# Layer-0 weight table kept once on 32 partitions, loaded from the scalar queue, with its identity add and the building of the mixing matrices moved into the main loop

A Trainium2 kernel in raw Bass, reviewed for correctness before it was run.

## The reference

~~~python
import numpy as np
import jax
import jax.numpy as jnp
def _softmax(x, axis=-1):
    return jax.nn.softmax(x, axis=axis)
def _gelu(x):
    return jax.nn.gelu(x, approximate=True)
def _silu(x):
    return jax.nn.silu(x)
def _sigmoid(x):
    return jax.nn.sigmoid(x)
def _layernorm(x, axis=-1, eps=1e-05):
    m = jnp.mean(x, axis=axis, keepdims=True)
    v = jnp.var(x, axis=axis, keepdims=True)
    return (x - m) / jnp.sqrt(v + eps)
def _scatter_add(tgt, idx, src, axis=0):
    return tgt.at[idx].add(src)
def _segment_sum(src, seg, n):
    return jax.ops.segment_sum(src, seg, n)
kernel_name = 'mk_cond_resid_d2_seqx_r8_648957'
def setup_inputs(seed: int=0):
    np.random.seed(seed)
    _w = jnp.asarray
    def _rec_inputs():
        import jax
        import jax.numpy as jnp
        _rk = jax.random.key(seed)
        x = -7.109e-05 + 0.9999 * jax.random.normal(jax.random.fold_in(_rk, 1), (64, 32, 512), jnp.float32)
        _lenS = 32 - jax.random.randint(jax.random.fold_in(_rk, 7), (64,), 0, max(1, 32 // 4) + 1, jnp.int32)
        _lenS2 = 32 - jax.random.randint(jax.random.fold_in(_rk, 8), (64,), 0, max(1, 32 // 4) + 1, jnp.int32)
        itok_B_0_15 = jax.random.randint(jax.random.fold_in(_rk, 11), (64,), 0, 16, jnp.int32)
        itok_B_0_23 = jax.random.randint(jax.random.fold_in(_rk, 12), (64,), 0, 24, jnp.int32)
        return (x, itok_B_0_15, itok_B_0_23)
    x, itok_B_0_15, itok_B_0_23 = _rec_inputs()
    def _L0_cond_setup():
        import jax, jax.numpy as jnp
        import numpy as np
        B, C, T = (64, 32, 512)
        S, D = (16, 32)
        key = jax.random.key(seed)
        k1, k2, k3 = jax.random.split(key, 3)
        x = jax.random.normal(k1, (B, C, T), dtype=jnp.float32)
        condition = jax.random.randint(k2, (B,), 0, S, dtype=jnp.int64)
        bound = float(np.sqrt(6.0 / C))
        weights = jax.random.uniform(k3, (S, C, D), dtype=jnp.float32, minval=-bound, maxval=bound)
        return {'x': x, 'condition': condition, 'weights': weights}
    _L0_cond_all = _L0_cond_setup()
    _L0_cond_in = {k: v for k, v in _L0_cond_all.items() if k in ('weights',)}
    del _L0_cond_all
    def _L1_cond_setup():
        import jax, jax.numpy as jnp
        import numpy as np
        R = 16
        ALPHA = 32
        SCALING = ALPHA / R
        SLOTS = 32
        IN_F = 512
        OUT_F = 512
        B, T = (8, 128)
        key = jax.random.key(seed)
        k1, k2, k3, k4, k5, k6 = jax.random.split(key, 6)
        x = jax.random.normal(k1, (B, T, IN_F), dtype=jnp.float32)
        adapter_mapping = jax.random.randint(k2, (B,), 0, SLOTS, dtype=jnp.int32)
        W = jax.random.normal(k3, (OUT_F, IN_F), dtype=jnp.float32) * 0.02
        b = jax.random.normal(k4, (OUT_F,), dtype=jnp.float32) * 0.02
        lora_As = jax.random.normal(k5, (SLOTS, IN_F, R), dtype=jnp.float32) * 0.02
        lora_Bs = jax.random.normal(k6, (SLOTS, R, OUT_F), dtype=jnp.float32) * 0.02
        return {'x': x, 'adapter_mapping': adapter_mapping, 'W': W, 'b': b, 'lora_As': lora_As, 'lora_Bs': lora_Bs}
    _L1_cond_all = _L1_cond_setup()
    _L1_cond_in = {k: v for k, v in _L1_cond_all.items() if k in ('W', 'b', 'lora_As', 'lora_Bs')}
    del _L1_cond_all
    return {'x': x, 'itok_B_0_15': itok_B_0_15, 'itok_B_0_23': itok_B_0_23, 'L0_cond_weights': _L0_cond_in['weights'], 'L1_cond_W': _L1_cond_in['W'], 'L1_cond_b': _L1_cond_in['b'], 'L1_cond_lora_As': _L1_cond_in['lora_As'], 'L1_cond_lora_Bs': _L1_cond_in['lora_Bs']}
def reference(x, itok_B_0_15, itok_B_0_23, L0_cond_weights, L1_cond_W, L1_cond_b, L1_cond_lora_As, L1_cond_lora_Bs):
    import jax
    import jax.numpy as jnp
    def _L0_cond_ref(x, condition, weights):
        import jax, jax.numpy as jnp
        import numpy as np
        B, C, T = (64, 32, 512)
        S, D = (16, 32)
        W = weights[condition]
        return jnp.einsum('bct,bcd->bdt', x, W)
    def _L1_cond_ref(x, adapter_mapping, W, b, lora_As, lora_Bs):
        import jax, jax.numpy as jnp
        import numpy as np
        R = 16
        ALPHA = 32
        SCALING = ALPHA / R
        SLOTS = 32
        IN_F = 512
        OUT_F = 512
        B, T = (8, 128)
        base_out = jnp.einsum('bti,oi->bto', x, W) + b
        A = lora_As[adapter_mapping]
        Bm = lora_Bs[adapter_mapping]
        lora_h = jnp.einsum('bti,bir->btr', x, A)
        lora_out = jnp.einsum('btr,bro->bto', lora_h, Bm)
        return base_out + lora_out * SCALING
    x = x + _L0_cond_ref(x, itok_B_0_15, L0_cond_weights)
    x = x + _L1_cond_ref(x, itok_B_0_23, L1_cond_W, L1_cond_b, L1_cond_lora_As, L1_cond_lora_Bs)
    return x
_drawn_inputs = setup_inputs
def setup_inputs(seed=0):
    import zlib
    import numpy as np
    out = dict(_drawn_inputs(seed))
    spreads = {}
    factors = {'L1_cond_b': 5.712}
    for name, (base, spread) in spreads.items():
        noise = np.random.default_rng([zlib.crc32(name.encode()), seed]).standard_normal(out[name].shape)
        drawn = base * np.exp(spread * noise) if base else spread * noise
        out[name] = jnp.asarray(drawn.astype(out[name].dtype))
    for name, factor in factors.items():
        out[name] = (out[name] * factor).astype(out[name].dtype)
    return out
~~~

## The kernel before

This version passed the check below.

~~~python
from contextlib import ExitStack
import concourse.bass as bass
from concourse import mybir
F32 = mybir.dt.float32
F32R = mybir.dt.float32r
BF16 = mybir.dt.bfloat16
I32 = mybir.dt.int32
U32 = mybir.dt.uint32
ALU = mybir.AluOpType
P = 128
ALPHA = 32
def lora_residual_program(nc, xt, ids_row, ids_of_p, w0, wt, bias, lora_a, lora_b, out):
    TILES, _, KC, _ = xt.shape
    S0, C = w0.shape[1], w0.shape[2]
    SLOTS, _, _, R = lora_a.shape
    T = KC * P
    O = wt.shape[2]
    J = P // C
    B = TILES * J
    SCALING = float(ALPHA // R)
    WARM_UP = 12
    NX = 3
    HALF = O // 2
    HJ = J // 2
    AC = HJ * R
    NW = AC + HALF
    WROW = AC + HALF + 2 * AC
    A_AT = (0, AC + HALF)
    MOV = (0, AC)
    H_PS = (0, HALF)
    Z_PS = (AC, 0)
    LAST = TILES - 1
    assert C == 32 and 2 * R == 32 and J == 4 and O == T == 512 and TILES % 2 == 0
    out_rows = out.rearrange("b c t -> (b c) t")
    with ExitStack() as ctx:
        def sb(name, shape, dt):
            return ctx.enter_context(nc.sbuf_tensor(name, shape, dt))
        def sem(name):
            return ctx.enter_context(nc.semaphore(name))
        ident = sb("ident", [P, P], F32)
        ident_c = sb("ident_c", [P, C], F32)
        own_mask = sb("own_mask", [P, P], F32)
        zeros = sb("zeros", [P, P], BF16)
        ids_sb = sb("ids_sb", [1, 2 * B], I32)
        ids_p_sb = sb("ids_p_sb", [P, TILES + 1], I32)
        r_of_p = sb("r_of_p", [P, 1], F32)
        b_index = sb("b_index", [P, TILES], U32)
        b_index_slot = [sb(f"b_index_slot{s}", [P, 1], U32) for s in range(2)]
        w0_raw = sb("w0_raw", [P, S0, C], F32)
        m_raw = [sb(f"m_raw{s}", [P, P], F32) for s in range(2)]
        m_hi = [sb(f"m_hi{s}", [P, P], F32R) for s in range(2)]
        m_lo = [sb(f"m_lo{s}", [P, P], F32R) for s in range(2)]
        w_raw = sb("w_raw", [P, KC, O], F32)
        wa = sb("wa", [P, KC, 2, 2, WROW], F32R)
        a_raw = [sb(f"a_raw{s}", [P, J, KC, R], F32) for s in range(2)]
        bias_sb = sb("bias_sb", [P, O], F32)
        b_raw = [sb(f"b_raw{s}", [P, O], F32) for s in range(2)]
        b_hi = [sb(f"b_hi{s}", [P, O], F32R) for s in range(2)]
        b_lo = [sb(f"b_lo{s}", [P, O], F32R) for s in range(2)]
        x_raw = [sb(f"x_raw{n}", [P, KC, P], F32) for n in range(NX)]
        x_hi = [sb(f"x_hi{s}", [P, KC, P], F32R) for s in range(2)]
        x_lo = [sb(f"x_lo{s}", [P, KC, P], F32R) for s in range(2)]
        h_split = [sb(f"h_split{s}", [P, J, 2, R], F32R) for s in range(2)]
        ht_sb = [sb(f"ht_sb{s}", [P, P], F32R) for s in range(2)]
        z_hi = [sb(f"z_hi{s}", [P, O], F32R) for s in range(2)]
        z_lo = [sb(f"z_lo{s}", [P, O], F32R) for s in range(2)]
        y_sb = [sb(f"y_sb{s}", [P, O], F32) for s in range(2)]
        z_ps = [ctx.enter_context(nc.psum_tensor(f"z_ps{s}", [P, 2, 512], F32)) for s in range(2)]
        y_ps = [ctx.enter_context(nc.psum_tensor(f"y_ps{s}", [P, 512], F32)) for s in range(2)]
        y_last = ctx.enter_context(nc.psum_tensor("y_last", [P, 512], F32))
        ht_ps = ctx.enter_context(nc.psum_tensor("ht_ps", [P, 512], F32))
        ids_loaded = sem("ids_loaded")
        ids_p_loaded = sem("ids_p_loaded")
        w0_loaded = sem("w0_loaded")
        bias_loaded = sem("bias_loaded")
        w_loaded = [sem(f"w_loaded{k}") for k in range(KC)]
        x_loaded = [sem(f"x_loaded{n}") for n in range(NX)]
        a_loaded = [sem(f"a_loaded{s}") for s in range(2)]
        b_gathered = [sem(f"b_gathered{s}") for s in range(2)]
        y_stored = [sem(f"y_stored{s}") for s in range(2)]
        zeros_ready = sem("zeros_ready")
        ident_zero = sem("ident_zero")
        ident_ready = sem("ident_ready")
        mask_zero = sem("mask_zero")
        mask_ready = sem("mask_ready")
        m_zero = sem("m_zero")
        r_ready = sem("r_ready")
        b_index_ready = sem("b_index_ready")
        b_index_copied = sem("b_index_copied")
        w0_plus_i = sem("w0_plus_i")
        m_raw_ready = sem("m_raw_ready")
        m_hi_ready = sem("m_hi_ready")
        w_plus_i = sem("w_plus_i")
        w_hi_ready = sem("w_hi_ready")
        w_ready = sem("w_ready")
        x_hi_ready = sem("x_hi_ready")
        x_ready = sem("x_ready")
        a_hi_ready = sem("a_hi_ready")
        a_ready = sem("a_ready")
        b_hi_ready = sem("b_hi_ready")
        b_ready = sem("b_ready")
        m_ready = sem("m_ready")
        main_done = sem("main_done")
        h_hi_ready = sem("h_hi_ready")
        h_ready = sem("h_ready")
        ht_computed = sem("ht_computed")
        ht_ready = sem("ht_ready")
        lora_done = sem("lora_done")
        z_hi_ready = sem("z_hi_ready")
        z_ready = sem("z_ready")
        y_computed = sem("y_computed")
        y_ready = sem("y_ready")
        block = ctx.enter_context(nc.Block())
        def cols(half):
            return slice(half * HALF, (half + 1) * HALF)
        def a_half(u, half):
            return a_raw[u % 2][:, half * HJ:(half + 1) * HJ, :, :].rearrange("p j k r -> p k j r")
        def a_place(u, half, lo):
            row, at = (0, A_AT[1] + half * AC) if u == LAST else (half, A_AT[u % 2])
            return wa[:, :, lo, row, at:at + AC].rearrange("p k (j r) -> p k j r", j=HJ)
        def h_of(u):
            if u == 0:
                return z_ps[0][:, 0, NW:NW + 2 * AC].rearrange("p (a j r) -> p a j r", a=2, j=HJ)
            if u == LAST:
                return z_ps[1][:, 0, HALF:HALF + 2 * AC].rearrange("p (a j r) -> p a j r", a=2, j=HJ)
            at = H_PS[u % 2]
            return z_ps[u % 2][:, :, at:at + AC].rearrange("p a (j r) -> p a j r", j=HJ)
        def h_part(u, e):
            return h_split[u % 2][:, :, e, :].rearrange("p (a j) r -> p a j r", a=2)
        def z_of(u, half):
            return z_ps[u % 2][:, half, Z_PS[u % 2]:Z_PS[u % 2] + HALF]
        def w_place(k, lo):
            return wa[:, k, lo, :, AC:AC + HALF]
        def w_whole(k):
            return w_raw[:, k, :].rearrange("p (a o) -> p a o", a=2)
        @block.sync
        def _(sp):
            adapters = [sp.alloc_register(f"adapter{j}") for j in range(J)]
            def load_w(k):
                sp.dma_start(w_raw[:, k, :], wt[:, k, :]).then_inc(w_loaded[k], 16)
            def load_x(u):
                if u >= NX:
                    sp.wait_ge(x_ready, u - NX + 1)
                sp.dma_start(x_raw[u % NX][:, :, :], xt[u]).then_inc(x_loaded[u % NX], 16)
            def load_a(u):
                if u >= 2:
                    sp.wait_ge(a_ready, 2 * (u - 1))
                sp.load(adapters, ids_sb[0:1, u * J:(u + 1) * J])
                for j in range(J):
                    slot = sp.snap(adapters[j], min_val=0, max_val=SLOTS - 1)
                    sp.dma_start(a_raw[u % 2][:, j:j + 1, :, :].rearrange("p j k r -> p j (k r)"),
                                 lora_a[bass.ds(slot, 1)].rearrange("s p k r -> p s (k r)")
                                 ).then_inc(a_loaded[u % 2], 16)
            def store_y(u):
                sp.wait_ge(y_ready, u + 1)
                sp.dma_start(out_rows[u * P:(u + 1) * P, :], y_sb[u % 2][:, :]).then_inc(y_stored[u % 2], 16)
            load_w(0)
            load_x(0)
            for k in range(1, KC):
                load_w(k)
            sp.wait_ge(ids_loaded, 16)
            load_a(0)
            load_x(1)
            load_a(1)
            load_x(2)
            sp.dma_start(w0_raw[:, :, :], w0).then_inc(w0_loaded, 16)
            for u in range(TILES):
                if u + 2 < TILES:
                    load_a(u + 2)
                if u + 3 < TILES:
                    load_x(u + 3)
                if u == 0:
                    sp.dma_start(bias_sb[:, :], bias.rearrange("(a o) -> a o", a=1).broadcast_to([P, O])
                                 ).then_inc(bias_loaded, 16)
                if u >= 2:
                    store_y(u - 2)
            store_y(LAST - 1)
            for half in range(2):
                sp.wait_ge(y_ready, LAST + 1 + half)
                sp.dma_start(out_rows[LAST * P:(LAST + 1) * P, cols(half)],
                             y_sb[LAST % 2][:, cols(half)]).then_inc(y_stored[LAST % 2], 16)
            sp.wait_ge(y_stored[0], 16 * (TILES // 2))
            sp.wait_ge(y_stored[1], 16 * (TILES // 2 + 1))
        @block.gpsimd
        def _(pool):
            pool.memset(ident[:, :], 0.0).then_inc(ident_zero, 1)
            pool.memset(ident_c[:, :], 0.0).then_inc(ident_zero, 1)
            for s in range(2):
                pool.memset(m_raw[s][:, :], 0.0).then_inc(m_zero, 1)
            pool.wait_ge(ident_zero, 2)
            pool.affine_select(out=ident[:, :], in_=ident[:, :], compare_op=ALU.not_equal, fill=1.0,
                               base=0, pattern=[[-1, P]], channel_multiplier=1).then_inc(ident_ready, 1)
            for j in range(J):
                pool.wait_ge(ident_ready, j + 1)
                pool.affine_select(out=ident_c[:, :], in_=ident_c[:, :], compare_op=ALU.not_equal, fill=1.0,
                                   base=-j * C, pattern=[[-1, C]], channel_multiplier=1).then_inc(ident_ready, 1)
            pool.wait_ge(ids_p_loaded, 16)
            pool.tensor_copy(r_of_p[:, :], ids_p_sb[:, TILES:TILES + 1]).then_inc(r_ready, 1)
            pool.wait_ge(r_ready, 1)
            pool.tensor_scalar(b_index[:, :], ids_p_sb[:, 0:TILES], float(R), r_of_p[:, 0:1],
                               ALU.mult, ALU.add).then_inc(b_index_ready, 1)
            pool.wait_ge(b_index_ready, 1)
            def gather_b(u):
                s = u % 2
                if u >= 2:
                    pool.wait_ge(b_gathered[s], 16 * (u // 2))
                    pool.wait_ge(b_ready, u - 1)
                pool.tensor_copy(b_index_slot[s][:, :], b_index[:, u:u + 1]).then_inc(b_index_copied, 1)
                pool.wait_ge(b_index_copied, u + 1)
                pool.indirect_dma_start(
                    b_raw[s][:, :], None, lora_b.rearrange("s r o -> (s r) o"),
                    bass.IndirectOffsetOnAxis(ap=b_index_slot[s][:, 0:1], axis=0)).then_inc(b_gathered[s], 16)
            def split_m(u):
                s = u % 2
                pool.wait_ge(m_raw_ready, u + 1)
                if u >= 2:
                    pool.wait_ge(y_computed, u - 1)
                pool.tensor_copy(m_hi[s][:, :], m_raw[s][:, :]).then_inc(m_hi_ready, 1)
                pool.wait_ge(m_hi_ready, u + 1)
                pool.tensor_tensor(m_lo[s][:, :], m_raw[s][:, :], m_hi[s][:, :], ALU.subtract).then_inc(m_ready, 1)
            pool.wait_ge(w_loaded[KC - 1], 16)
            gather_b(0)
            gather_b(1)
            split_m(0)
            split_m(1)
            for u in range(2, TILES):
                gather_b(u)
                split_m(u)
        @block.scalar
        def _(act):
            act.dma_start(ids_sb[:, :], ids_row).then_inc(ids_loaded, 16)
            act.dma_start(ids_p_sb[:, :], ids_of_p).then_inc(ids_p_loaded, 16)
            conds = [act.alloc_register(f"cond{j}") for j in range(J)]
            def build_m(u):
                s = u % 2
                if u >= 2:
                    act.wait_ge(m_ready, u - 1)
                act.load(conds, ids_sb[0:1, B + u * J:B + (u + 1) * J])
                slots = [act.snap(conds[j], min_val=0, max_val=S0 - 1) for j in range(J)]
                for j in range(J):
                    q = slice(j * C, (j + 1) * C)
                    last = act.copy(m_raw[s][q, q], w0_raw[q, bass.ds(slots[j], 1), :])
                last.then_inc(m_raw_ready, 1)
            def round_x(u):
                act.wait_ge(x_loaded[u % NX], 16 * (u // NX + 1))
                if u >= 2:
                    act.wait_ge(main_done, u - 1)
                act.copy(x_hi[u % 2][:, :, :], x_raw[u % NX][:, :, :]).then_inc(x_hi_ready, 1)
            def round_w(k):
                act.wait_ge(w_plus_i, k + 1)
                act.copy(w_place(k, 0), w_whole(k)).then_inc(w_hi_ready, 1)
            def round_a(u):
                act.wait_ge(a_loaded[u % 2], 16 * J * (u // 2 + 1))
                if u >= 2:
                    act.wait_ge(main_done, u - 1)
                for half in range(2):
                    act.copy(a_place(u, half, 0), a_half(u, half)).then_inc(a_hi_ready, 1)
            def round_b(u):
                act.wait_ge(b_gathered[u % 2], 16 * (u // 2 + 1))
                if u >= 2:
                    act.wait_ge(lora_done, 2 * (u - 1))
                act.copy(b_hi[u % 2][:, :], b_raw[u % 2][:, :]).then_inc(b_hi_ready, 1)
            def round_h(u):
                act.wait_ge(main_done, u + 1)
                if u >= 2:
                    act.wait_ge(ht_computed, u - 1)
                act.copy(h_part(u, 0), h_of(u)).then_inc(h_hi_ready, 1)
            def round_z(u, half):
                act.wait_ge(lora_done, 2 * u + half + 1)
                if u >= 2:
                    act.wait_ge(y_computed, u - 1)
                act.copy(z_hi[u % 2][:, cols(half)], z_of(u, half)).then_inc(z_hi_ready, 1)
            round_w(0)
            round_x(0)
            for k in range(1, KC):
                round_w(k)
            round_a(0)
            round_x(1)
            round_a(1)
            act.wait_ge(m_zero, 2)
            act.wait_ge(ids_loaded, 16)
            round_b(0)
            act.wait_ge(w0_plus_i, 1)
            build_m(0)
            build_m(1)
            for u in range(1, TILES):
                round_h(u - 1)
                if u < LAST:
                    round_x(u + 1)
                    round_a(u + 1)
                round_b(u)
                if u < LAST:
                    build_m(u + 1)
                if u == LAST:
                    round_h(u)
                for half in range(2):
                    round_z(u - 1, half)
            for half in range(2):
                round_z(LAST, half)
        @block.vector
        def _(dve):
            nc.vector.memset(zeros[:, :], 0.0).then_inc(zeros_ready, 1)
            nc.vector.memset(own_mask[:, :], 0.0).then_inc(mask_zero, 1)
            dve.wait_ge(mask_zero, 1)
            for j in range(J):
                q = slice(j * C, (j + 1) * C)
                last = nc.vector.memset(own_mask[q, q], SCALING)
            last.then_inc(mask_ready, 1)
            def rest_x(u):
                dve.wait_ge(x_hi_ready, u + 1)
                nc.vector.tensor_tensor(x_lo[u % 2][:, :, :], x_raw[u % NX][:, :, :], x_hi[u % 2][:, :, :],
                                        ALU.subtract).then_inc(x_ready, 1)
            def add_identity(k):
                dve.wait_ge(w_loaded[k], 16)
                diagonal = w_raw[:, k, k * P:(k + 1) * P]
                nc.vector.tensor_tensor(diagonal, diagonal, ident[:, :], ALU.add).then_inc(w_plus_i, 1)
            def rest_w(k):
                dve.wait_ge(w_hi_ready, k + 1)
                nc.vector.tensor_tensor(w_place(k, 1), w_whole(k), w_place(k, 0),
                                        ALU.subtract).then_inc(w_ready, 1)
            def rest_a(u):
                for half in range(2):
                    dve.wait_ge(a_hi_ready, 2 * u + half + 1)
                    nc.vector.tensor_tensor(a_place(u, half, 1), a_half(u, half), a_place(u, half, 0),
                                            ALU.subtract).then_inc(a_ready, 1)
            def rest_b(u):
                dve.wait_ge(b_hi_ready, u + 1)
                nc.vector.tensor_tensor(b_lo[u % 2][:, :], b_raw[u % 2][:, :], b_hi[u % 2][:, :],
                                        ALU.subtract).then_inc(b_ready, 1)
            def rest_h(u):
                dve.wait_ge(h_hi_ready, u + 1)
                nc.vector.tensor_tensor(h_part(u, 1), h_of(u), h_part(u, 0), ALU.subtract).then_inc(h_ready, 1)
            def mask_ht(u):
                dve.wait_ge(ht_computed, u + 1)
                nc.vector.tensor_tensor(ht_sb[u % 2][:, :], ht_ps[:, 0:P], own_mask[:, :],
                                        ALU.mult).then_inc(ht_ready, 1)
            def rest_z(u, half):
                dve.wait_ge(z_hi_ready, 2 * u + half + 1)
                nc.vector.tensor_tensor(z_lo[u % 2][:, cols(half)], z_of(u, half), z_hi[u % 2][:, cols(half)],
                                        ALU.subtract).then_inc(z_ready, 1)
            def finish_y(u):
                dve.wait_ge(y_computed, u + 1)
                if u >= 2:
                    dve.wait_ge(y_stored[u % 2], 16 * (u // 2))
                nc.vector.tensor_tensor(y_sb[u % 2][:, :], y_ps[u % 2][:, :], bias_sb[:, :],
                                        ALU.add).then_inc(y_ready, 1)
            dve.wait_ge(ident_ready, 1)
            add_identity(0)
            rest_x(0)
            rest_w(0)
            for k in range(1, KC):
                add_identity(k)
                rest_w(k)
            rest_a(0)
            rest_x(1)
            rest_a(1)
            dve.wait_ge(w0_loaded, 16)
            dve.wait_ge(ident_ready, 1 + J)
            nc.vector.tensor_tensor(w0_raw[:, :, :], w0_raw[:, :, :],
                                    ident_c[:, :].rearrange("p (a d) -> p a d", a=1).broadcast_to([P, S0, C]),
                                    ALU.add).then_inc(w0_plus_i, 1)
            rest_b(0)
            dve.wait_ge(mask_ready, 1)
            dve.wait_ge(bias_loaded, 16)
            for u in range(1, LAST):
                rest_h(u - 1)
                rest_x(u + 1)
                rest_a(u + 1)
                mask_ht(u - 1)
                if u >= 2:
                    finish_y(u - 2)
                rest_b(u)
                for half in range(2):
                    rest_z(u - 1, half)
            rest_h(LAST - 1)
            rest_b(LAST)
            mask_ht(LAST - 1)
            finish_y(LAST - 2)
            rest_h(LAST)
            rest_z(LAST - 1, 0)
            rest_z(LAST - 1, 1)
            mask_ht(LAST)
            rest_z(LAST, 0)
            finish_y(LAST - 1)
            rest_z(LAST, 1)
            dve.wait_ge(y_stored[LAST % 2], 16 * (LAST // 2))
            for half in range(2):
                dve.wait_ge(y_computed, LAST + 1 + half)
                nc.vector.tensor_tensor(y_sb[LAST % 2][:, cols(half)], (y_ps[LAST % 2], y_last)[half][:, cols(half)],
                                        bias_sb[:, cols(half)], ALU.add).then_inc(y_ready, 1)
        @block.tensor
        def _(pe):
            pe.wait_ge(zeros_ready, 1)
            for _ in range(WARM_UP):
                nc.tensor.matmul(ht_ps[:, :].rearrange("p (a c) -> p a c", c=P), zeros[:, :],
                                 zeros[:, :].rearrange("p (a c) -> p a c", a=1).broadcast_to([P, 512 // P, P]),
                                 start=True, stop=True)
            def products(u, k, target, moving, first, last):
                s = u % 2
                for lo_x, lo_w in ((0, 0), (0, 1), (1, 0)):
                    done = nc.tensor.matmul(target, (x_lo if lo_x else x_hi)[s][:, k, :], moving(lo_w),
                                            start=first and not lo_x and not lo_w, stop=last and lo_x == 1,
                                            skip_group_check=True)
                return done
            def main_chunk(u, k, half):
                s = u % 2
                return products(u, k, z_ps[s][:, half, 0:NW],
                                lambda lo: wa[:, k, lo, half, MOV[s]:MOV[s] + NW], k == 0, k == KC - 1)
            def wait_main(u):
                pe.wait_ge(x_ready, u + 1)
                pe.wait_ge(a_ready, 2 * (u + 1))
                if u >= 2:
                    pe.wait_ge(z_ready, 2 * (u - 1))
            def transpose_h(u):
                pe.wait_ge(h_ready, u + 1)
                nc.tensor.transpose(ht_ps[:, 0:P],
                                    h_split[u % 2][:, :, :, :].rearrange("p j e r -> p (j e r)").bitcast(F32),
                                    ident[:, :]).then_inc(ht_computed, 1)
            def lora(u, half):
                pe.wait_ge(ht_ready, u + 1)
                pe.wait_ge(b_ready, u + 1)
                for b_part in (b_hi, b_lo):
                    last = nc.tensor.matmul(z_of(u, half), ht_sb[u % 2][:, :], b_part[u % 2][:, cols(half)],
                                            start=False, stop=True, skip_group_check=True)
                last.then_inc(lora_done, 1)
            def mix(u, half=None):
                s = u % 2
                at = slice(0, O) if half is None else cols(half)
                target = (y_last if half == 1 else y_ps[s])[:, at]
                pe.wait_ge(z_ready, 2 * u + (2 if half is None else half + 1))
                pe.wait_ge(m_ready, u + 1)
                if u >= 2:
                    pe.wait_ge(y_ready, u - 1)
                nc.tensor.matmul(target, m_hi[s][:, :], z_hi[s][:, at], start=True, stop=False,
                                 skip_group_check=True)
                nc.tensor.matmul(target, m_lo[s][:, :], z_hi[s][:, at], start=False, stop=False,
                                 skip_group_check=True)
                nc.tensor.matmul(target, m_hi[s][:, :], z_lo[s][:, at], start=False, stop=True,
                                 skip_group_check=True).then_inc(y_computed, 1)
            pe.wait_ge(x_ready, 1)
            for k in range(KC):
                for lo_x, lo_w in ((0, 0), (1, 0), (0, 1)):
                    pe.wait_ge(w_ready if lo_w else w_hi_ready, k + 1)
                    for half in range(2):
                        nc.tensor.matmul(z_of(0, half), (x_lo if lo_x else x_hi)[0][:, k, :],
                                         wa[:, k, lo_w, half, AC:AC + HALF],
                                         start=k == 0 and not lo_x and not lo_w, stop=k == KC - 1 and lo_w == 1,
                                         skip_group_check=True)
            pe.wait_ge(a_ready, 2)
            for k in range(KC):
                last = products(0, k, z_ps[0][:, 0, NW:NW + 2 * AC].rearrange("p (a c) -> p a c", a=2),
                                lambda lo: wa[:, k, lo, :, A_AT[0]:A_AT[0] + AC], False, k == KC - 1)
            last.then_inc(main_done, 1)
            for u in range(1, LAST):
                wait_main(u)
                main_chunk(u, 0, 0)
                main_chunk(u, 0, 1)
                if u >= 2:
                    mix(u - 2)
                transpose_h(u - 1)
                main_chunk(u, 1, 0)
                main_chunk(u, 1, 1)
                lora(u - 1, 0)
                lora(u - 1, 1)
                main_chunk(u, 2, 0)
                main_chunk(u, 2, 1)
                main_chunk(u, 3, 0)
                main_chunk(u, 3, 1).then_inc(main_done, 1)
            def last_chunk(k, half):
                n = (HALF + 2 * AC, HALF)[half]
                return products(LAST, k, z_ps[1][:, half, 0:n], lambda lo: wa[:, k, lo, half, AC:AC + n],
                                k == 0, k == KC - 1)
            wait_main(LAST)
            last_chunk(0, 0)
            last_chunk(1, 0)
            mix(LAST - 2)
            transpose_h(LAST - 1)
            last_chunk(2, 0)
            last_chunk(3, 0).then_inc(main_done, 1)
            lora(LAST - 1, 0)
            lora(LAST - 1, 1)
            last_chunk(0, 1)
            last_chunk(1, 1)
            transpose_h(LAST)
            last_chunk(2, 1)
            lora(LAST, 0)
            mix(LAST - 1)
            last_chunk(3, 1)
            lora(LAST, 1)
            mix(LAST, 0)
            mix(LAST, 1)
def kernel(**inputs):
    import numpy as _np
    import concourse.bacc as _bacc
    from concourse import mybir as _mybir
    from concourse.bass_utils import run_bass_kernel_spmd as _run
    x = _np.asarray(inputs["x"])
    B, C, T = x.shape
    J, KC = P // C, T // P
    TILES = B // J
    cond = _np.asarray(inputs["itok_B_0_15"])
    adapter = _np.asarray(inputs["itok_B_0_23"])
    w0 = _np.asarray(inputs["L0_cond_weights"])
    lora_a = _np.asarray(inputs["L1_cond_lora_As"])
    R = lora_a.shape[2]
    laid = {
        "xt": x.reshape(TILES, P, KC, P).transpose(0, 3, 2, 1),
        "ids_row": _np.concatenate([adapter, cond]).astype(_np.int32).reshape(1, 2 * B),
        "ids_of_p": _np.concatenate([_np.repeat(adapter.reshape(TILES, J).T, C, axis=0),
                                     (_np.arange(P) % R).reshape(P, 1)], axis=1).astype(_np.int32),
        "w0": _np.tile(w0.transpose(1, 0, 2), (J, 1, 1)),
        "wt": _np.asarray(inputs["L1_cond_W"]).T.reshape(KC, P, -1).transpose(1, 0, 2),
        "bias": _np.asarray(inputs["L1_cond_b"]),
        "lora_a": lora_a.reshape(-1, KC, P, R).transpose(0, 2, 1, 3),
        "lora_b": _np.asarray(inputs["L1_cond_lora_Bs"]),
    }
    nc = _bacc.Bacc("TRN2", target_bir_lowering=False, num_devices=1)
    arrays, args = {}, []
    for name in laid:
        a = _np.ascontiguousarray(laid[name])
        arrays[f"in_{name}"] = a
        args.append(nc.dram_tensor(f"in_{name}", a.shape, _mybir.dt.from_np(a.dtype), kind="ExternalInput").ap())
    args.append(nc.dram_tensor("out", x.shape, _mybir.dt.float32, kind="ExternalOutput").ap())
    lora_residual_program(nc, *args)
    r = _run(nc, [arrays], core_ids=[0])
    return r.results[0]["out"]
~~~

## The change

The change stops replicating the layer-0 weights over four partition groups. `w0_raw` becomes `[C, S0, C]`, the load is a quarter of the size, and ScalarE writes each diagonal block of `m_raw` from the same 32 partitions. `ident_c` and its four `affine_select` passes go away, because `ident[0:C, 0:C]` serves as the identity. The load moves to the scalar queue at the start, and the identity add and the first `build_m` calls leave the prologue, so that each mixing matrix is built nearer to its use.

~~~diff
--- before.py
+++ after.py
@@ -10,9 +10,9 @@
 P = 128
 ALPHA = 32
 def lora_residual_program(nc, xt, ids_row, ids_of_p, w0, wt, bias, lora_a, lora_b, out):
     TILES, _, KC, _ = xt.shape
-    S0, C = w0.shape[1], w0.shape[2]
+    C, S0, _ = w0.shape
     SLOTS, _, _, R = lora_a.shape
     T = KC * P
     O = wt.shape[2]
     J = P // C
@@ -37,17 +37,16 @@
             return ctx.enter_context(nc.sbuf_tensor(name, shape, dt))
         def sem(name):
             return ctx.enter_context(nc.semaphore(name))
         ident = sb("ident", [P, P], F32)
-        ident_c = sb("ident_c", [P, C], F32)
         own_mask = sb("own_mask", [P, P], F32)
         zeros = sb("zeros", [P, P], BF16)
         ids_sb = sb("ids_sb", [1, 2 * B], I32)
         ids_p_sb = sb("ids_p_sb", [P, TILES + 1], I32)
         r_of_p = sb("r_of_p", [P, 1], F32)
         b_index = sb("b_index", [P, TILES], U32)
         b_index_slot = [sb(f"b_index_slot{s}", [P, 1], U32) for s in range(2)]
-        w0_raw = sb("w0_raw", [P, S0, C], F32)
+        w0_raw = sb("w0_raw", [C, S0, C], F32)
         m_raw = [sb(f"m_raw{s}", [P, P], F32) for s in range(2)]
         m_hi = [sb(f"m_hi{s}", [P, P], F32R) for s in range(2)]
         m_lo = [sb(f"m_lo{s}", [P, P], F32R) for s in range(2)]
         w_raw = sb("w_raw", [P, KC, O], F32)
@@ -162,9 +161,8 @@
             load_a(0)
             load_x(1)
             load_a(1)
             load_x(2)
-            sp.dma_start(w0_raw[:, :, :], w0).then_inc(w0_loaded, 16)
             for u in range(TILES):
                 if u + 2 < TILES:
                     load_a(u + 2)
                 if u + 3 < TILES:
@@ -183,18 +181,13 @@
             sp.wait_ge(y_stored[1], 16 * (TILES // 2 + 1))
         @block.gpsimd
         def _(pool):
             pool.memset(ident[:, :], 0.0).then_inc(ident_zero, 1)
-            pool.memset(ident_c[:, :], 0.0).then_inc(ident_zero, 1)
             for s in range(2):
                 pool.memset(m_raw[s][:, :], 0.0).then_inc(m_zero, 1)
-            pool.wait_ge(ident_zero, 2)
+            pool.wait_ge(ident_zero, 1)
             pool.affine_select(out=ident[:, :], in_=ident[:, :], compare_op=ALU.not_equal, fill=1.0,
                                base=0, pattern=[[-1, P]], channel_multiplier=1).then_inc(ident_ready, 1)
-            for j in range(J):
-                pool.wait_ge(ident_ready, j + 1)
-                pool.affine_select(out=ident_c[:, :], in_=ident_c[:, :], compare_op=ALU.not_equal, fill=1.0,
-                                   base=-j * C, pattern=[[-1, C]], channel_multiplier=1).then_inc(ident_ready, 1)
             pool.wait_ge(ids_p_loaded, 16)
             pool.tensor_copy(r_of_p[:, :], ids_p_sb[:, TILES:TILES + 1]).then_inc(r_ready, 1)
             pool.wait_ge(r_ready, 1)
             pool.tensor_scalar(b_index[:, :], ids_p_sb[:, 0:TILES], float(R), r_of_p[:, 0:1],
@@ -229,8 +222,9 @@
         @block.scalar
         def _(act):
             act.dma_start(ids_sb[:, :], ids_row).then_inc(ids_loaded, 16)
             act.dma_start(ids_p_sb[:, :], ids_of_p).then_inc(ids_p_loaded, 16)
+            act.dma_start(w0_raw[:, :, :], w0).then_inc(w0_loaded, 16)
             conds = [act.alloc_register(f"cond{j}") for j in range(J)]
             def build_m(u):
                 s = u % 2
                 if u >= 2:
@@ -238,9 +232,9 @@
                 act.load(conds, ids_sb[0:1, B + u * J:B + (u + 1) * J])
                 slots = [act.snap(conds[j], min_val=0, max_val=S0 - 1) for j in range(J)]
                 for j in range(J):
                     q = slice(j * C, (j + 1) * C)
-                    last = act.copy(m_raw[s][q, q], w0_raw[q, bass.ds(slots[j], 1), :])
+                    last = act.copy(m_raw[s][q, q], w0_raw[:, bass.ds(slots[j], 1), :])
                 last.then_inc(m_raw_ready, 1)
             def round_x(u):
                 act.wait_ge(x_loaded[u % NX], 16 * (u // NX + 1))
                 if u >= 2:
@@ -279,20 +273,19 @@
             round_a(1)
             act.wait_ge(m_zero, 2)
             act.wait_ge(ids_loaded, 16)
             round_b(0)
-            act.wait_ge(w0_plus_i, 1)
-            build_m(0)
-            build_m(1)
             for u in range(1, TILES):
                 round_h(u - 1)
                 if u < LAST:
                     round_x(u + 1)
                     round_a(u + 1)
                 round_b(u)
-                if u < LAST:
-                    build_m(u + 1)
+                if u == 1:
+                    act.wait_ge(w0_plus_i, 1)
+                build_m(u - 1)
                 if u == LAST:
+                    build_m(u)
                     round_h(u)
                 for half in range(2):
                     round_z(u - 1, half)
             for half in range(2):
@@ -353,20 +346,20 @@
                 rest_w(k)
             rest_a(0)
             rest_x(1)
             rest_a(1)
-            dve.wait_ge(w0_loaded, 16)
-            dve.wait_ge(ident_ready, 1 + J)
-            nc.vector.tensor_tensor(w0_raw[:, :, :], w0_raw[:, :, :],
-                                    ident_c[:, :].rearrange("p (a d) -> p a d", a=1).broadcast_to([P, S0, C]),
-                                    ALU.add).then_inc(w0_plus_i, 1)
             rest_b(0)
             dve.wait_ge(mask_ready, 1)
             dve.wait_ge(bias_loaded, 16)
             for u in range(1, LAST):
                 rest_h(u - 1)
                 rest_x(u + 1)
                 rest_a(u + 1)
+                if u == 1:
+                    dve.wait_ge(w0_loaded, 16)
+                    nc.vector.tensor_tensor(w0_raw[:, :, :], w0_raw[:, :, :],
+                                            ident[0:C, 0:C].rearrange("p (a d) -> p a d", a=1).broadcast_to([C, S0, C]),
+                                            ALU.add).then_inc(w0_plus_i, 1)
                 mask_ht(u - 1)
                 if u >= 2:
                     finish_y(u - 2)
                 rest_b(u)
@@ -507,9 +500,9 @@
         "xt": x.reshape(TILES, P, KC, P).transpose(0, 3, 2, 1),
         "ids_row": _np.concatenate([adapter, cond]).astype(_np.int32).reshape(1, 2 * B),
         "ids_of_p": _np.concatenate([_np.repeat(adapter.reshape(TILES, J).T, C, axis=0),
                                      (_np.arange(P) % R).reshape(P, 1)], axis=1).astype(_np.int32),
-        "w0": _np.tile(w0.transpose(1, 0, 2), (J, 1, 1)),
+        "w0": w0.transpose(1, 0, 2),
         "wt": _np.asarray(inputs["L1_cond_W"]).T.reshape(KC, P, -1).transpose(1, 0, 2),
         "bias": _np.asarray(inputs["L1_cond_b"]),
         "lora_a": lora_a.reshape(-1, KC, P, R).transpose(0, 2, 1, 3),
         "lora_b": _np.asarray(inputs["L1_cond_lora_Bs"]),
~~~

## The check

The check is the build for the chip, then a run in the instruction-level simulator with its race detector on. The run must end, and the outputs must be finite and agree with the reference within bounds. The ways it can end:

A. it passes
B. a data race: two accesses to the same memory (SBUF, PSUM or DRAM) that nothing orders, a PSUM bank conflict among them
C. a semaphore race: a wait that different increments can meet, or an increment or clear that is not ordered with a wait and can change what the wait sees
D. deadlock or hang: instructions wait on each other for ever, whether the build finds the cycle, the simulator stops, or the run times out
E. NaN or inf turns up in an output or on the way
F. wrong values: finite, but they differ from the reference by more than the check allows
G. a read of memory that was never written or still holds another tile's data, or an access out of bounds
H. the build refuses the kernel: no space, an operand or instruction that the hardware rules do not allow, or a check of the builder such as low-precision accumulation
I. the chip stops the program with an error

## The review, before the run

**Shapes and layout.** The host passes `w0.transpose(1, 0, 2)`, which is `[C, S0, D]`, and `C, S0, _ = w0.shape` matches it. `ident[0:C, 0:C]` viewed as `[C, 1, C]` and broadcast to `[C, S0, C]` adds 1 where c equals d, as before. Both inputs of that add start at partition 0. The copy `act.copy(m_raw[s][q, q], w0_raw[:, bass.ds(slots[j], 1), :])` reads 32 partitions from 0 and writes 32 partitions from 32j. Input and output start on quadrant boundaries and have equal counts. Safe.

**`w0_raw` ordering.** The DMA increments `w0_loaded` by 16 and DVE waits for 16 before the in-place add. ACT waits `w0_plus_i` 1 before the first `build_m`. Safe.

**`ident`.** There is now one memset before the `affine_select`, and `wait_ge(ident_zero, 1)` counts it. DVE waits `ident_ready` 1 before `add_identity(0)`, so the later add is covered too. No wait for `1 + J` remains.

**`m_raw` reuse.** `build_m(u)` still waits `m_ready` ≥ u-1, which `split_m(u-2)` raises. ACT still waits `m_zero` 2 before the loop. The new calls cover 0..LAST-1 plus LAST in the last trip, so each matrix is built once and in order. No race here.

**First trip, u = 1.** `round_h(0)`, `round_x(2)`, `round_a(2)` and `round_b(1)` need nothing from the new code. DVE reaches the w0 add after `rest_h(0)`, `rest_x(2)` and `rest_a(2)`, whose inputs ACT produces before it waits on `w0_plus_i`. There is no cycle there. `build_m(0)` raises `m_raw_ready` to 1 and Pool runs `split_m(0)`.

**ACT against Pool, the place that deserves the least trust.** Pool's order is unchanged: `gather_b(0)`, `gather_b(1)`, `split_m(0)`, `split_m(1)`, then `gather_b(u)`, `split_m(u)` from u = 2. Before the change ACT built matrices 0 and 1 ahead of the loop, so `split_m(1)` never held up `gather_b(2)`. Now `build_m(u - 1)` comes after `round_b(u)`. At u = 2:

- ACT enters `round_b(2)` and waits `b_gathered[0]` ≥ 16 * (2 // 2 + 1) = 32. Only `gather_b(0)` has incremented it, so it holds 16. The second 16 comes from `gather_b(2)`.
- `gather_b(2)` stands behind `split_m(1)` in Pool's in-order stream. `split_m(1)` opens with `pool.wait_ge(m_raw_ready, u + 1)`, which is 2.
- `m_raw_ready` is 1. The second increment comes from `build_m(1)`, which ACT issues only after `round_b(2)`.

ACT waits for Pool and Pool waits for ACT. TILES is 64 / 4 = 16, so trip 2 exists. No other instruction increments either semaphore. `gather_b(2)`'s two opening waits (`b_gathered[0]` ≥ 16, `b_ready` ≥ 1) are already met and its wait on `b_index_copied` needs only its own copy, so the position of `split_m(1)` is the whole obstacle.

The other engines follow. DVE stops in `rest_b(2)` on `b_hi_ready` 3. PE finishes tile 2's main products and `lora(1, ·)`, then stops in `wait_main(3)` on `z_ready` 4. SP stores tile 0 and stops in `store_y(1)`.

The same cycle would recur at every u ≥ 2, since `round_b(u)` needs `gather_b(u)`, which follows `split_m(u-1)`, which needs `build_m(u-1)`. Issuing `build_m(u - 1)` before `round_b(u)` breaks it. So does issuing `gather_b(u)` ahead of `split_m(u - 1)` on Pool.

**Numerics.** The values are the same as before; nothing in the splits or accumulation flags changes.

**Earlier failures.** The build sees smaller buffers and ordinary access patterns. Every access up to the stall is ordered by the waits above, so no race should be reported first.

Chances: A 2%, B 1%, C 0.5%, D 94%, E 0.3%, F 0.5%, G 0.5%, H 1%, I 0.2%.

Forecast: D

## The result

The version deadlocked.

~~~text
DeadlockException: Deadlock detected!
simulate(): machine quiescent with 31 timeline(s) still parked — deadlock:
  core 0 I-1789: parked on SemWait { wait: SyncWait { sync_type: semaphore, id: 136, ant_name: Some("b_hi_ready"), wait_mode: sem_ge_imm, wait_value: Some(3), wait_reg: None }, receive_overhead_ns: 7 }
  core 0 I-1791: parked on DeviceAcquire { device: Engine { engine: DVE, component: WAIT_STAGE }, role: OTHER, parts: DeviceParts { mask: 65535, mode: 0 } }
  core 0 I-1793: parked on DeviceAcquire { device: Engine { engine: DVE, component: WAIT_STAGE }, role: OTHER, parts: DeviceParts { mask: 65535, mode: 0 } }
  core 0 I-1795: parked on DeviceAcquire { device: Engine { engine: DVE, component: WAIT_STAGE }, role: OTHER, parts: DeviceParts { mask: 65535, mode: 0 } }
  core 0 I-1797: parked on DeviceAcquire { device: Engine { engine: DVE, component: WAIT_STAGE }, role: OTHER, parts: DeviceParts { mask: 65535, mode: 0 } }
  core 0 I-1799: parked on DeviceAcquire { device: Engine { engine: DVE, component: WAIT_STAGE }, role: OTHER, parts: DeviceParts { mask: 65535, mode: 0 } }
  core 0 I-1801: parked on DeviceAcquire { device: Engine { engine: DVE, component: WAIT_STAGE }, role: OTHER, parts: DeviceParts { mask: 65535, mode: 0 } }
  core 0 I-1803: parked on DeviceAcquire { device: Engine { engine: DVE, component: WAIT_STAGE }, role: OTHER, parts: DeviceParts { mask: 65535, mode: 0 } }
  core 0 I-1805: parked on DeviceAcquire { device: Engine { engine: DVE, component: WAIT_STAGE }, role: OTHER, parts: DeviceParts { mask: 65535, mode: 0 } }
  core 0 I-1813: parked on DeviceAcquire { device: Engine { engine: DVE, component: ISSUE_QUEUE }, role: OTHER, parts: DeviceParts { mask: 65535, mode: 0 } }
  core 0 I-2196: parked on DeviceAcquire { device: Engine { engine: PE, component: WAIT_STAGE }, role: OTHER, parts: DeviceParts { mask: 65535, mode: 0 } }
  core 0 I-2196: parked on SemWait { wait: SyncWait { sync_type: semaphore, id: 146, ant_name: Some("z_ready"), wait_mode: sem_ge_imm, wait_value: Some(4), wait_reg: None }, receive_overhead_ns: 29 }
  core 0 I-2197: parked on DeviceAcquire { device: Engine { engine: PE, component: WAIT_STAGE }, role: OTHER, parts: DeviceParts { mask: 65535, mode: 0 } }
  core 0 I-2198: parked on DeviceAcquire { device: Engine { engine: PE, component: WAIT_STAGE }, role: OTHER, parts: DeviceParts { mask: 65535, mode: 0 } }
  core 0 I-2199: parked on DeviceAcquire { device: Engine { engine: PE, component: WAIT_STAGE }, role: OTHER, parts: DeviceParts { m
~~~

## The repair

A later version passed the same check. Against the failing version:

~~~diff
--- before.py
+++ after.py
@@ -214,10 +214,9 @@
             pool.wait_ge(w_loaded[KC - 1], 16)
             gather_b(0)
             gather_b(1)
-            split_m(0)
-            split_m(1)
-            for u in range(2, TILES):
-                gather_b(u)
+            for u in range(TILES):
+                if u + 2 < TILES:
+                    gather_b(u + 2)
                 split_m(u)
         @block.scalar
         def _(act):
@@ -349,7 +348,6 @@
             rest_a(1)
             rest_b(0)
             dve.wait_ge(mask_ready, 1)
-            dve.wait_ge(bias_loaded, 16)
             for u in range(1, LAST):
                 rest_h(u - 1)
                 rest_x(u + 1)
@@ -360,6 +358,8 @@
                                             ident[0:C, 0:C].rearrange("p (a d) -> p a d", a=1).broadcast_to([C, S0, C]),
                                             ALU.add).then_inc(w0_plus_i, 1)
                 mask_ht(u - 1)
+                if u == 2:
+                    dve.wait_ge(bias_loaded, 16)
                 if u >= 2:
                     finish_y(u - 2)
                 rest_b(u)
~~~

## Which parts matter

Each of these was run through the same check:

- only the part of the repair at lines 217 to 220 (from `split_m(0)`) of the failing version: passed the check
- only the part of the repair at lines 352 to 352 (from `dve.wait_ge(bias_loaded, 16)`) of the failing version: deadlocked, as before
- only the part of the repair at lines 363 to 363 (from `if u >= 2:`) of the failing version: deadlocked, as before

## Why

**The fault.** The deadlock comes from where one ScalarE call now stands against one GpSimd call. Inside ScalarE's loop the change writes `round_b(u)`, then `build_m(u - 1)`. GpSimd's order was left alone: `gather_b(0)`, `gather_b(1)`, `split_m(0)`, `split_m(1)`, then `gather_b(u)`, `split_m(u)` from u = 2.

Code order of the four places in the cycle:

- ScalarE, trip u = 2: `round_b(2)` comes first, `build_m(1)` after it.
- GpSimd: `split_m(1)` comes first, `gather_b(2)` after it.

The waits, counted:

- `round_b(2)` waits `act.wait_ge(b_gathered[u % 2], 16 * (u // 2 + 1))`, which is `b_gathered[0]` ≥ 32. Only `gather_b(0)` has run on that slot, so it holds 16. The other 16 come from `gather_b(2)`.
- `split_m(1)` waits `pool.wait_ge(m_raw_ready, u + 1)`, which is 2. ScalarE has finished `build_m(0)` in trip 1, so the value is 1. The next increment comes from `build_m(1)`.

So ScalarE at `round_b(2)` waits for `gather_b(2)`, behind `split_m(1)`. GpSimd at `split_m(1)` waits for `build_m(1)`, behind `round_b(2)`. Every further increment of either semaphore stands later in the same two streams.

In the earlier version, `build_m(0)` and `build_m(1)` stood ahead of the loop and trip u built matrix u + 1. `build_m(u - 1)` was therefore issued before trip u's `round_b(u)`, and the same GpSimd order passed.

**The message.** The two semaphore waits printed are downstream of the cycle. `b_hi_ready` 3 is VectorE in `rest_b(2)`, waiting for the copy at the end of `round_b(2)`. `z_ready` 4 is TensorE in `wait_main(3)`; it needs `rest_z(1, 0)` and `rest_z(1, 1)`, which follow `rest_b(2)` on VectorE. The list is cut off, so ScalarE's and GpSimd's own parked waits are not seen. They are derived from the code.

**The repair.** The new GpSimd loop issues `gather_b(u + 2)` before `split_m(u)`. `gather_b(2)` now stands before `split_m(0)`. In general `gather_b(t)` follows `split_m(t - 3)`, which needs `build_m(t - 3)`. ScalarE issues that in trip t - 2, before the `round_b(t)` of trip t.

Of the waits inside `gather_b(t)`, `b_ready` ≥ t - 1 is met by `rest_b(t - 2)`, which does not depend on gather t, and the wait on `b_gathered` needs only earlier gathers. The cycle is removed and not hidden: this part only reorders calls, and drops or weakens no wait or increment. This part alone passed the check.

The other two parts move `dve.wait_ge(bias_loaded, 16)` from before VectorE's loop to trip 2. Each of them alone deadlocked as before. They have nothing to do with the fault: VectorE parked at `rest_b(2)`, which is past the old bias wait, so that wait had been met.

**Not settled.** Putting `build_m(u - 1)` before `round_b(u)` on ScalarE should also break the cycle by the same counting; not run. No run separates the shrinking of `w0_raw`, the move of its load or the late identity add from the new place of `build_m`. All three remain in the version that passed.

## On a chip

It would hang on a chip too: two in-order instruction streams each wait for an increment that stands behind the other's wait, and no timing can change that. This rests on the code and on the Trainium skill's "Debugging Trainium Hangs", which names an unsatisfiable set of semaphore waits as a cause of kernel-level hangs. No chip run is shown.

## The review in hindsight

The review was right, and it named the cycle that the repair opens. The deciding step was to count the gather semaphore at trip 2 and then look at what stands ahead of its producer: "`gather_b(2)` stands behind `split_m(1)` in Pool's in-order stream." It compared ScalarE's new order with a GpSimd order that the diff does not touch.

It also predicted the downstream stops: `rest_b(2)` on `b_hi_ready` 3 and `wait_main(3)` on `z_ready` 4. Both appear in the message with those values. Its claim that VectorE would stop there also clears the bias wait, which the runs of the parts confirm.

Of its two remedies, moving the gather ahead of the split is the direction the repair took. The repair runs the gather two tiles ahead of the split, where the review put it ahead of `split_m(u - 1)`. The review's exact forms were not run. No real flaw shows.

## What to carry to other kernels

When work moves later on one engine, list every instruction on other engines that waits for it, and then everything queued behind those waits. A gather with all its own waits met can still be held up by an unrelated wait ahead of it in the same stream. For each pair of engines that signal both ways, compare the two code orders at the first trip where a buffer slot is reused, and count the semaphores there. Waits printed in a deadlock report may lie downstream of the cycle, so follow each back to its producer.
